# A change to a kernel

A Trainium2 kernel in raw Bass. Each change is traced through the code before it is run; then its result is given, and at the end why.

## The inputs

The reference program's inputs, by name, type and shape:

~~~text
x: float32 [1, 16, 2048, 2048]
L0_conv_weights: float32 [15, 16, 16]
L0_conv_bias: float32 [15]
~~~

## The kernel

This version passes the check below. Lines that stand in the diff are not repeated here, as marked.

~~~python
from contextlib import ExitStack
import numpy as np
import concourse.bass as bass
from concourse import mybir
from concourse.alu_op_type import AluOpType as ALU
F32 = mybir.dt.float32
BF16 = mybir.dt.bfloat16
ACT = mybir.ActivationFunctionType
AX_X = mybir.AxisListType.X
P = 128
C = 16
N = 2048
GROUPS = 8
EPS = 1e-5
BANK = 512
# ... lines 16 to 22 stand in the diff
B = 256
NB = N // B
M_BLOCK = B // Q
M_UNIT = 8
UNIT = M_UNIT * B
UNITS = M_BLOCK // M_UNIT
PIECE = 2 * UNIT
PIECES = UNITS // 2
SB = B // 32
C8 = C // 2
BLOCKS = NB + NB * (NB - 1) // 2
DIAG_BLOCKS = NB
FREE = 2
LEAD = 3
PIECE_DMAS = Q * 16
STRIP_DMAS = SB * 2 * 16
V_DIAG, V_ROW, V_COL, VP = 0, 32, 64, 96
W_DIRECT, W_TURNED = 8, 6
FEEDS = {
    "A": (5, 12, 7),
    "B": (9, 13, 10),
    "D": (0, 3, 1),
    "K": (11, 14, W_DIRECT),
    "K2": (None, None, W_TURNED),
    "DK": (2, 4, None),
# ... lines 48 to 54 stand in the diff
    c1 = p // ROWS1
    out = {k: np.zeros((P, n), np.float32) for k, n in CONSTS.items()}
    per = P // GROUPS
# ... lines 58 to 65 stand in the diff
            out["to_halves"][c * ROWS1, half * H + c * Q:half * H + (c + 1) * Q] = 1.0
    out["eye"][p, p] = 1.0
    for part in range(3):
        for which in range(2):
            for o in range(C):
                row = 32 * part + C * which + o
# ... lines 72 to 77 stand in the diff
        def sb(name, shape, dt=F32):
            return ctx.enter_context(nc.sbuf_tensor(name, shape, dt))
        def sem(name):
            return ctx.enter_context(nc.semaphore(name))
        turned_in = sb("turned_in", [P, SB * C8 * B])
        turned_out = sb("turned_out", [P, SB * C8 * B])
        mixed_in = sb("mixed_in", [P, 2, PIECE])
        result = sb("result", [P, 2 * PIECE + B])
        psum = ctx.enter_context(nc.psum_tensor("psum", [P, 8, BANK], F32))
        mix = sb("mix", [P, P])
        spread = sb("spread", [P, P], BF16)
        along = sb("along", [VP, N], BF16)
        per_row = sb("per_row", [P, N // Q])
        on_diag = sb("on_diag", [H, N // Q])
        along_now = sb("along_now", [VP, 2, B], BF16)
        per_row_now = sb("per_row_now", [P, 2, M_BLOCK])
        mask = sb("mask", [P, Q])
# ... lines 95 to 108 stand in the diff
            const[k] = result[:, at:at + n]
            at += n
        all_consts = result[:, 3 * N:at]
        def table(rows, n):
            nonlocal at
            at += n
            assert at <= 2 * PIECE + B
# ... lines 116 to 122 stand in the diff
        w_lower = table(P, C)
        w_upper = table(P, C)
        ones_row = table(P, P)
# ... lines 126 to 142 stand in the diff
        bias_ready, diag_masked = sem("bias_ready"), sem("diag_masked")
        direct_stored = [sem(f"direct_stored{k}") for k in range(2)]
        turned_stored = [sem(f"turned_stored{k}") for k in range(2)]
        x_m = x.rearrange("c (m q) s -> c m q s", q=Q)
        out_m = out.rearrange("c (m q) s -> c m q s", q=Q)
        def block_of(p):
            return p & (NB - 1), (p + (p >> 3)) & (NB - 1)
        def place(eng, p):
            return tuple(z if isinstance(z, int) else eng.snap(eng.to_reg(z)) for z in block_of(p))
        def half_of(par):
            return H if par == 0 else 0
        def direct_dram(t, at_block, kk, rr):
            r, s = at_block
            return t[:, bass.ds(r * M_BLOCK + kk * 2 * M_UNIT, 2 * M_UNIT), rr, bass.ds(s * B, B)]
        def turned_dram(t, at_block, b, h):
            r, s = at_block
            return t[h * C8:(h + 1) * C8, bass.ds(s * B + b * 32, 32), bass.ds(r * B, B)].rearrange("c s r -> s c r")
        def piece_side(t, slot, rr):
            return t[rr:H:Q, slot * PIECE:(slot + 1) * PIECE].rearrange("p (m s) -> p m s", s=B)
        def strip_side(t, par, b, h):
            lo = half_of(par) + 32 * h
            return t[lo:lo + 32, b * C8 * B:(b + 1) * C8 * B].rearrange("p (c r) -> p c r", c=C8)
        def unit_strips(t, par, k):
            lo = half_of(par)
            v = t[lo:lo + H, :].rearrange("p (b c r) -> p b c r", b=SB, c=C8)
            return v[:, :, :, k * M_UNIT * Q:(k + 1) * M_UNIT * Q].rearrange("p b c (m q) -> p m b c q", q=Q)
        mixed_flat = mixed_in[:, :, :].rearrange("p k n -> p (k n)")
        def unit_cols(k):
            return ((k // 2) % 2) * PIECE + (k % 2) * UNIT
        def wait_if(eng, semaphore, value):
            if not isinstance(value, int) or value > 0:
                eng.wait_ge(semaphore, value)
        block = ctx.enter_context(nc.Block())
        @block.sync
# ... lines 177 to 183 stand in the diff
                    sp.wait_ge(rows_read, i * RING1 + (k + 1))
                    sp.wait_ge(cols_read, i * RING1 + (k + 1))
                    sp.wait_ge(pool_read, i * RING1 + (k + 1))
                    load_tile(i * RING1 + (RING1 + k), k)
            def load_piece(at_block, kk):
                slot = kk % 2
                for rr in range(Q):
                    sp.dma_start(piece_side(mixed_flat, slot, rr), direct_dram(x_m, at_block, kk, rr)).then_inc(direct_loaded[slot], 16)
            def load_strips(at_block, par, bs):
                for b in bs:
                    for h in range(2):
                        sp.dma_start(strip_side(turned_in, par, b, h), turned_dram(x, at_block, b, h)).then_inc(turned_loaded[par], 16)
            first = block_of(0)
# ... lines 197 to 208 stand in the diff
                    sp.wait_ge(mixed, p * UNITS + (2 * kk + 2))
                    if kk < 2:
                        load_piece(here, kk + 2)
                    else:
                        load_piece(following, kk - 2)
            block_loads(0, 0)
            block_loads(1, 1)
            with sp.Fori(1, BLOCKS // 2 - 1) as i:
                block_loads(i * 2, 0)
                block_loads(i * 2 + 1, 1)
            block_loads(BLOCKS - 2, 0)
            block_loads(BLOCKS - 1, 1, last=True)
        @block.gpsimd
        def _(pool):
            nc.gpsimd.memset(pool_sum, 0.0).then_inc(pool_cleared, 1)
            pool.wait_ge(pool_cleared, 1)
            def sum_columns(i):
                for k in range(RING1):
                    pool.wait_ge(tile_loaded[k], i * 16 + 16)
                    wait_if(pool, pool_read, i * RING1 + k)
                    nc.gpsimd.tensor_tensor(pool_sum, pool_sum, tiles[:, k, PE_COLS:N], ALU.add).then_inc(pool_read, 1)
            sum_columns(0)
            with pool.Fori(1, TILES1 // RING1) as i:
                sum_columns(i)
            def store_piece(p, at_block, kk):
                slot = kk % 2
                pool.wait_ge(taken, p * UNITS + (2 * kk + 2 + FREE))
                for rr in range(Q):
                    pool.dma_start(direct_dram(out_m, at_block, kk, rr), piece_side(result, slot, rr)).then_inc(direct_stored[slot], 16)
            def store_strips(at_block, par, bs):
                for b in bs:
                    for h in range(2):
                        pool.dma_start(turned_dram(out, at_block, b, h), strip_side(turned_out, par, b, h)).then_inc(turned_stored[par], 16)
            def block_stores(p, before=None):
                here = place(pool, p)
                behind = None if before is None else place(pool, p - 1)
                if before is not None:
                    pool.wait_ge(taken, p * UNITS + FREE)
                for kk in range(PIECES):
                    if before is not None:
                        store_strips(behind, before, range(3 * kk, min(3 * kk + 3, SB)))
                    store_piece(p, here, kk)
            with pool.Fori(0, DIAG_BLOCKS // 2) as i:
                block_stores(i * 2)
                block_stores(i * 2 + 1)
            block_stores(DIAG_BLOCKS)
            with pool.Fori(DIAG_BLOCKS // 2, BLOCKS // 2 - 1) as i:
                block_stores(i * 2 + 1, 0)
                block_stores(i * 2 + 2, 1)
            block_stores(BLOCKS - 1, 0)
            pool.wait_ge(taken, BLOCKS * UNITS + FREE)
            store_strips(block_of(BLOCKS - 1), 1, range(SB))
            for slot in range(2):
                pool.wait_ge(direct_stored[slot], BLOCKS * PIECES // 2 * PIECE_DMAS)
# ... lines 263 to 270 stand in the diff
                        act.dma_start(w_vec[base:base + C, slot, :], weights[which]).then_inc(weights_loaded, 16)
            for half, (lower, upper) in enumerate(((W_DIRECT, W_TURNED), (W_TURNED, W_DIRECT))):
                for dst, which in ((w_lower, lower), (w_upper, upper)):
# ... lines 274 to 289 stand in the diff
                nc.scalar.copy(along_now[:, par, :], along[:, bass.ds(s * B, B)]).then_inc(bias_ready, 1)
            act.wait_ge(setup_done, 1)
            bias_slices(0, 0)
            def evacuate_block(p, par, last=False):
# ... lines 294 to 299 stand in the diff
                    if k % 2 == 0:
                        wait_if(act, direct_stored[(k // 2) % 2], p * (2 * PIECE_DMAS) + (k // 4) * PIECE_DMAS)
                        wait_if(act, taken, p * UNITS + k)
                    banks = psum[:, 4 * (k % 2):4 * (k % 2) + 4, :].rearrange("p b (m s) -> p (b m) s", s=B)
                    for m in range(M_UNIT):
                        lo = unit_cols(k) + m * B
                        one = nc.scalar.activation(result[:, lo:lo + B], banks[:, m, :], ACT.Identity,
                                                   bias=per_row_now[:, par, k * M_UNIT + m:k * M_UNIT + m + 1])
                    one.then_inc(evacuated, 1)
            evacuate_block(0, 0)
            evacuate_block(1, 1)
            with act.Fori(1, BLOCKS // 2 - 1) as i:
                evacuate_block(i * 2, 0)
                evacuate_block(i * 2 + 1, 1)
            evacuate_block(BLOCKS - 2, 0)
            evacuate_block(BLOCKS - 1, 1, last=True)
# ... lines 316 to 348 stand in the diff
            for rr in range(Q):
# ... lines 350 to 355 stand in the diff
            pe.wait_ge(setup_done, 1)
            def mix_block(p, par):
                for k in range(UNITS):
                    if k == 0:
                        pe.wait_ge(bias_ready, p * 2 + 2)
                    if k % 2 == 0:
                        pe.wait_ge(direct_loaded[(k // 2) % 2], p * (2 * PIECE_DMAS) + (k // 4 + 1) * PIECE_DMAS)
                    pe.wait_ge(turned_ready, p * UNITS + (k + 1))
                    pe.wait_ge(evacuated, p * UNITS + (k + 1))
                    for j in range(4):
                        lo = unit_cols(k) + j * BANK
                        nc.tensor.matmul(psum[:, 4 * (k % 2) + j, :], mix[:, :], mixed_flat[:, lo:lo + BANK],
                                         start=True, stop=False, skip_group_check=True)
                    for j in range(4):
                        one = nc.tensor.matmul(psum[:, 4 * (k % 2) + j, :].rearrange("p (m s) -> p m s", s=B),
                                               spread[0:VP, :],
                                               along_now[:, par, :].unsqueeze(1).to_broadcast([VP, BANK // B, B]),
                                               start=False, stop=True, skip_group_check=True)
                    one.then_inc(mixed, 1)
            with pe.Fori(0, BLOCKS // 2) as i:
                mix_block(i * 2, 0)
                mix_block(i * 2 + 1, 1)
        @block.vector
        def _(dve):
            v = nc.vector
            steps = [0]
            def link(ins):
# ... lines 383 to 395 stand in the diff
                v.tensor_copy(row_mix[:, rr, rr:H:Q], slot_of["A"])
                v.tensor_copy(row_mix[:, rr, H + rr:P:Q], slot_of["B"])
                v.tensor_copy(diag_mix[:, rr, rr:H:Q], slot_of["D"])
            for part in range(3):
                v.tensor_copy(along_mix[:, 32 * part:32 * part + C], slot_of["B"])
                v.tensor_copy(along_mix[:, 32 * part + C:32 * part + 2 * C], slot_of["A"])
            link(v.tensor_tensor(slot_of["K"], slot_of["K"], slot_of["K2"], ALU.add))
            for half in range(2):
                v.tensor_copy(const_mix[:, half * H:(half + 1) * H].rearrange("p (o q) -> p o q", q=Q),
                              slot_of["K"].unsqueeze(2).to_broadcast([VP, C, Q]))
            v.tensor_copy(const_diag_mix.rearrange("p (o q) -> p o q", q=Q),
# ... lines 407 to 441 stand in the diff
            link(v.tensor_tensor(col(12), col(11), col(8), ALU.mult))
            link(v.tensor_scalar(col(13), col(12), -0.5, 1.5, ALU.mult, ALU.add))
# ... lines 444 to 486 stand in the diff
                dve.wait_ge(taken, p * UNITS + (k + FREE))
                v.tensor_tensor(diag_add[:, :, :],
                                on_diag[:, bass.ds(r * M_BLOCK + k * M_UNIT, M_UNIT)].unsqueeze(2).to_broadcast([H, M_UNIT, Q]),
                                mask[0:H, :].unsqueeze(1).to_broadcast([H, M_UNIT, Q]), ALU.mult).then_inc(diag_masked, 1)
                dve.wait_ge(diag_masked, p * UNITS + (k + 1))
                lo = unit_cols(k) + k * M_UNIT * Q
                step = B + Q
                here = result[0:H, lo:lo + M_UNIT * step].rearrange("p (m s) -> p m s", s=step)[:, :, 0:Q]
                v.tensor_tensor(here, here, diag_add[:, :, :], ALU.add).then_inc(taken, 1)
            def turn_back(p, par, k):
                dve.wait_ge(evacuated, p * UNITS + (k + 1 + FREE))
                if k == 0:
                    wait_if(dve, turned_stored[par], p * (STRIP_DMAS // 2) - (DIAG_BLOCKS + par) * (STRIP_DMAS // 2))
                lo = unit_cols(k)
                v.transpose(unit_strips(turned_out, par, k), result[H:P, lo:lo + UNIT]).then_inc(taken, 1)
            def ahead(p, par, k, last):
                if k + LEAD < UNITS:
                    turn(p, par, k + LEAD)
                elif not last:
                    turn(p + 1, 1 - par, k + LEAD - UNITS)
            def finish_block(p, par, diagonal=False, last=False):
                for k in range(UNITS):
                    if diagonal:
                        add_diagonal(p, k)
# ... lines 511 to 518 stand in the diff
            finish_block(DIAG_BLOCKS, 0)
            finish_block(DIAG_BLOCKS + 1, 1)
            with dve.Fori(DIAG_BLOCKS // 2 + 1, BLOCKS // 2 - 1) as i:
                finish_block(i * 2, 0)
                finish_block(i * 2 + 1, 1)
            finish_block(BLOCKS - 2, 0)
            finish_block(BLOCKS - 1, 1, last=True)
def kernel(x, L0_conv_weights, L0_conv_bias):
    import concourse.bacc as bacc
    from concourse.bass_utils import run_bass_kernel_spmd
    nc = bacc.Bacc("TRN2", target_bir_lowering=False, num_devices=1)
    arrays = {
        "in_x": np.ascontiguousarray(x),
        "in_weights": np.ascontiguousarray(L0_conv_weights),
        "in_bias": np.ascontiguousarray(L0_conv_bias),
        "in_consts": constants(),
    }
    aps = {n: nc.dram_tensor(n, a.shape, mybir.dt.from_np(a.dtype), kind="ExternalInput").ap() for n, a in arrays.items()}
    out = nc.dram_tensor("out_0", (1, C, N, N), F32, kind="ExternalOutput").ap()
    program(nc, aps["in_x"].rearrange("a c r s -> (a c) r s"), aps["in_weights"], aps["in_bias"], aps["in_consts"],
            out.rearrange("a c r s -> (a c) r s"))
    r = run_bass_kernel_spmd(nc, [arrays], core_ids=[0])
    return r.results[0]["out_0"]
~~~

## The check

Each version is built for the chip and then run in the instruction-level simulator with its race detector on. The run must end, and the outputs must be finite and agree with the reference within bounds. A version can fail by a data race, a semaphore race, a deadlock, NaN or inf, wrong values, a read of memory that it has not written, or a refusal by the build. The simulator fills memory that was never written with NaN and refuses most reads of bytes that still belong to an earlier tile.

## Change 1, to the kernel above

~~~diff
--- before.py
+++ after.py
@@ -16,7 +16,7 @@
 ROWS1 = P // C
 TILES1 = N // ROWS1
 RING1 = 8
-PE_COLS = 3 * BANK
+PE_COLS = 2 * BANK
 POOL_COLS = N - PE_COLS
 Q = 4
 H = C * Q
@@ -48,7 +48,8 @@
 }
 SLOTS = list(FEEDS)
 SMALL_DMAS = sum(w is not None for f in FEEDS.values() for w in f) + 4 * Q + 1
-CONSTS = {"group": P, "ones": VP, "to_vectors": VP, "to_halves": P, "eye": P, "spread": P, "mask": Q, "mask8": ROWS1}
+CONSTS = {"diag_rows": VP, "mean_rows": VP, "column_rows": VP, "none": VP, "group": P, "to_vectors": VP, "to_halves": P,
+          "eye": P, "spread": P, "mask": Q, "mask8": ROWS1, "unit": 1}
 CONST_COLS = sum(CONSTS.values())
 def constants():
     p = np.arange(P)
@@ -58,8 +59,9 @@
     out["group"][:] = (p[:, None] // per == p[None, :] // per) / per
     for c in range(C):
         mine = c1 == c
-        out["ones"][mine, V_ROW + c] = 1.0
-        out["ones"][mine, V_COL + c] = 1.0
+        out["diag_rows"][mine, V_DIAG + c] = 1.0
+        out["mean_rows"][mine, V_ROW + c] = 1.0
+        out["column_rows"][mine, V_COL + c] = 1.0
         for base in (V_DIAG, V_ROW, V_COL):
             out["to_vectors"][c * ROWS1, base + c] = 1.0
         for half in range(2):
@@ -72,6 +74,8 @@
                 out["spread"][row, which * H + o * Q:which * H + (o + 1) * Q] = 1.0
     out["mask"][p, p % Q] = 1.0
     out["mask8"][p, p % ROWS1] = 1.0
+    out["unit"][:] = 1.0
+    out["unit"][V_COL:V_COL + C] = 1.0 / N
     return np.concatenate([out[k] for k in CONSTS], 1)
 def program(nc, x, weights, bias, consts, out):
     with ExitStack() as ctx:
@@ -95,14 +99,16 @@
         small = sb("small", [P, 64])
         diag_add = sb("diag_add", [H, M_UNIT, Q])
         tiles = turned_out[:, :].rearrange("p (k n) -> p k n", k=RING1)
-        vec = result[0:VP, 0:N]
-        full = result[0:VP, N:2 * N]
-        pool_sum = result[:, N:N + POOL_COLS]
-        row_stats = result[:, N + 512:N + 1024].rearrange("p (t k) -> p t k", k=2)
-        chunk_stats = result[:, N + 1024:N + 1024 + RING1 * 24].rearrange("p (k j f) -> p k j f", k=RING1, f=6)
-        ring_stats = result[:, N + 1280:N + 1280 + 2 * RING1].rearrange("p (k f) -> p k f", f=2)
+        masked_diag = result[:, 0:N]
+        masked_mean = result[:, N:2 * N]
         work = result[:, 2 * N:3 * N]
-        parts = work.bitcast(BF16)
+        pool_sum = work[:, 0:POOL_COLS]
+        row_stats = work[:, 1024:1536].rearrange("p (t k) -> p t k", k=2)
+        chunk_stats = work[:, 1536:1536 + RING1 * 24].rearrange("p (k j f) -> p k j f", k=RING1, f=6)
+        ring_stats = work[:, 1792:1792 + 2 * RING1].rearrange("p (k f) -> p k f", f=2)
+        vec = turned_out[0:VP, 0:N]
+        full = turned_out[0:VP, N:2 * N]
+        middle = turned_out[0:VP, 2 * N:2 * N + N // 2].bitcast(BF16)
         at = 3 * N
         const = {}
         for k, n in CONSTS.items():
@@ -116,7 +122,7 @@
             return result[0:rows, at - n:at]
         row_mix = table(VP, Q * P).rearrange("p (q n) -> p q n", q=Q)
         diag_mix = table(VP, Q * H).rearrange("p (q n) -> p q n", q=Q)
-        along_mix = table(VP, VP)
+        along_mix = work[0:VP, 1824:1824 + VP]
         const_mix = table(VP, P)
         const_diag_mix = table(VP, H)
         w_vec = table(VP, len(SLOTS) * C).rearrange("p (k o) -> p k o", o=C)
@@ -126,17 +132,20 @@
         bias_col = table(P, 1)
         def col(n, rows=P, width=1, base=0):
             return small[base:base + rows, n:n + width]
+        psum_flat = psum[:, :, :].rearrange("p b n -> p (b n)")
         tile_loaded = [sem(f"tile_loaded{k}") for k in range(RING1)]
         rows_read, cols_read, pool_read = sem("rows_read"), sem("cols_read"), sem("pool_read")
         pool_cleared = sem("pool_cleared")
         rows_merged, rows_kept = sem("rows_merged"), sem("rows_kept")
-        consts_loaded, weights_loaded, diag_loaded = sem("consts_loaded"), sem("weights_loaded"), sem("diag_loaded")
+        consts_loaded, weights_loaded = sem("consts_loaded"), sem("weights_loaded")
         zeroed = sem("zeroed")
         dve_step = sem("dve_step")
-        masked_means, vectors_summed, vectors_raw = sem("masked_means"), sem("vectors_summed"), sem("vectors_raw")
+        vectors_masked, vectors_summed, full_copied = sem("vectors_masked"), sem("vectors_summed"), sem("full_copied")
+        along_ready = sem("along_ready")
         mean_ready, mean_summed, spread_ready, var_summed = sem("mean_ready"), sem("mean_summed"), sem("spread_ready"), sem("var_summed")
         var_ready, std_ready, scale_ready, scale_moved = sem("var_ready"), sem("std_ready"), sem("scale_ready"), sem("scale_moved")
         vectors_ready, tables_summed, setup_done = sem("vectors_ready"), sem("tables_summed"), sem("setup_done")
+        scale_kept, means_ready = sem("scale_kept"), sem("means_ready")
         turned_loaded = [sem(f"turned_loaded{k}") for k in range(2)]
         direct_loaded = [sem(f"direct_loaded{k}") for k in range(2)]
         turned_ready, mixed, evacuated, taken = sem("turned_ready"), sem("mixed"), sem("evacuated"), sem("taken")
@@ -177,7 +186,9 @@
         def _(sp):
             def load_tile(t, k):
                 sp.dma_start(tiles[:, k, :], x[:, bass.ds(t * ROWS1, ROWS1), :]).then_inc(tile_loaded[k], 16)
-            for k in range(RING1):
+            load_tile(0, 0)
+            sp.dma_start(all_consts, consts).then_inc(consts_loaded, 16)
+            for k in range(1, RING1):
                 load_tile(k, k)
             with sp.Fori(0, TILES1 // RING1 - 1) as i:
                 for k in range(RING1):
@@ -197,12 +208,14 @@
             load_strips(first, 0, range(SB))
             load_piece(first, 0)
             load_piece(first, 1)
+            load_strips(block_of(1), 1, range(SB))
             def block_loads(p, par, last=False):
                 here, following = place(sp, p), None if last else place(sp, p + 1)
-                if not last:
+                ahead = not last and not (isinstance(p, int) and p == 0)
+                if ahead:
                     wait_if(sp, turned_ready, p * UNITS)
                 for kk in range(PIECES):
-                    if not last and kk < 2:
+                    if ahead and kk < 2:
                         load_strips(following, 1 - par, range(4 * kk, 4 * kk + 4))
                     if last and kk >= 2:
                         continue
@@ -263,8 +276,7 @@
                 pool.wait_ge(turned_stored[slot], (BLOCKS - DIAG_BLOCKS) // 2 * STRIP_DMAS)
         @block.scalar
         def _(act):
-            act.dma_start(all_consts, consts).then_inc(consts_loaded, 16)
-            act.wait_ge(zeroed, 3)
+            act.wait_ge(zeroed, 2)
             for slot, name in enumerate(SLOTS):
                 for base, which in zip((V_DIAG, V_ROW, V_COL), FEEDS[name]):
                     if which is not None:
@@ -274,16 +286,15 @@
                     for rr in range(Q):
                         act.dma_start(dst[half * H + rr:(half + 1) * H:Q, :], weights[which]).then_inc(weights_loaded, 16)
             act.dma_start(bias_col[0:15, :], bias.rearrange("(p a) -> p a", a=1)).then_inc(weights_loaded, 16)
-            flat = x.rearrange("c r s -> c (r s)")
-            act.dma_start(vec[V_DIAG:V_DIAG + C, :], flat[:, 0:(N - 1) * (N + 1) + 1:N + 1],
-                          allow_slow_non_contiguous=True).then_inc(diag_loaded, 16)
-            act.wait_ge(vectors_summed, 1)
-            nc.scalar.copy(vec[V_ROW:V_ROW + C, :].rearrange("p (t k) -> p k t", k=ROWS1),
-                           psum[V_ROW:V_ROW + C, 4:8, :].rearrange("p b (k t) -> p (b k) t", t=TILES1)).then_inc(vectors_raw, 1)
-            nc.scalar.mul(vec[V_COL:V_COL + C, :].rearrange("p (b n) -> p b n", n=BANK),
-                          psum[V_COL:V_COL + C, 0:4, :], 1.0 / N).then_inc(vectors_raw, 1)
             act.wait_ge(var_ready, 1)
             nc.scalar.activation(col(9), col(8), ACT.Sqrt).then_inc(std_ready, 1)
+            act.wait_ge(vectors_summed, 1)
+            act.wait_ge(scale_kept, 1)
+            nc.scalar.activation(vec, psum_flat[0:VP, 0:N], ACT.Identity, bias=col(19, VP), scale=col(18, VP),
+                                 accum_out=col(21, VP)).then_inc(vectors_ready, 1)
+            act.wait_ge(tables_summed, 1)
+            for j in range(4):
+                nc.scalar.copy(full[:, j * BANK:(j + 1) * BANK], psum[0:VP, j, :]).then_inc(full_copied, 1)
             def bias_slices(p, par):
                 r, s = block_of(p)
                 nc.scalar.copy(per_row_now[:, par, :], per_row[:, bass.ds(r * M_BLOCK, M_BLOCK)]).then_inc(bias_ready, 1)
@@ -294,6 +305,8 @@
                 act.wait_ge(bias_ready, p * 2 + 2)
                 for k in range(UNITS):
                     act.wait_ge(mixed, p * UNITS + (k + 1))
+                    if k == 1 and isinstance(p, int) and p == 1:
+                        act.wait_ge(along_ready, 4)
                     if k == 1 and not last:
                         act.wait_ge(evacuated, p * UNITS + FREE)
                         bias_slices(p + 1, 1 - par)
@@ -316,33 +329,42 @@
         @block.tensor
         def _(pe):
             pe.wait_ge(consts_loaded, 16)
-            def column_sums(t, k, first=False):
-                pe.wait_ge(tile_loaded[k], t * 16 + 16)
-                for j in range(PE_COLS // BANK):
-                    one = nc.tensor.matmul(psum[0:VP, j, :], const["ones"], tiles[:, k, j * BANK:(j + 1) * BANK],
-                                           start=first, stop=False, skip_group_check=True)
-                one.then_inc(cols_read, 1)
-            for k in range(RING1):
-                column_sums(0, k, first=(k == 0))
+            def column_sums(i, first=False):
+                for k in range(RING1):
+                    pe.wait_ge(tile_loaded[k], i * 16 + 16)
+                    for j in range(PE_COLS // BANK):
+                        one = nc.tensor.matmul(psum[0:VP, j, :], const["column_rows"], tiles[:, k, j * BANK:(j + 1) * BANK],
+                                               start=(first and k == 0), stop=False, skip_group_check=True)
+                    one.then_inc(cols_read, 1)
+            def place_rows(i):
+                pe.wait_ge(vectors_masked, i + 1)
+                lo = i * (RING1 * ROWS1)
+                for name, masked in (("diag_rows", masked_diag), ("mean_rows", masked_mean)):
+                    nc.tensor.matmul(psum_flat[0:VP, bass.ds(lo, RING1 * ROWS1)], const[name],
+                                     masked[:, bass.ds(lo, RING1 * ROWS1)], start=False, stop=False, skip_group_check=True)
+            for j in range(PE_COLS // BANK, 4):
+                nc.tensor.matmul(psum[0:VP, j, :], const["none"], all_consts[:, 0:BANK], start=True, stop=False,
+                                 skip_group_check=True)
+            column_sums(0, first=True)
             with pe.Fori(1, TILES1 // RING1) as i:
-                for k in range(RING1):
-                    column_sums(i, k)
+                column_sums(i)
+                place_rows(i - 1)
+            place_rows(TILES1 // RING1 - 1)
             pe.wait_ge(pool_read, TILES1)
-            nc.tensor.matmul(psum[0:VP, 3, :], const["ones"], pool_sum, start=True, stop=True)
-            pe.wait_ge(masked_means, 1)
-            for j in range(4):
-                one = nc.tensor.matmul(psum[0:VP, 4 + j, :], const["ones"], work[:, j * BANK:(j + 1) * BANK],
-                                       start=True, stop=True)
+            for j in range(PE_COLS // BANK, 4):
+                one = nc.tensor.matmul(psum[0:VP, j, :], const["column_rows"],
+                                       pool_sum[:, j * BANK - PE_COLS:(j + 1) * BANK - PE_COLS],
+                                       start=False, stop=True, skip_group_check=True)
             one.then_inc(vectors_summed, 1)
-            pe.wait_ge(vectors_raw, 2)
             pe.wait_ge(mean_ready, 1)
-            nc.tensor.matmul(psum[:, 0, 0:1], const["group"], col(0), start=True, stop=True).then_inc(mean_summed, 1)
+            nc.tensor.matmul(psum[:, 4, 0:1], const["group"], col(0), start=True, stop=True).then_inc(mean_summed, 1)
             pe.wait_ge(spread_ready, 1)
-            nc.tensor.matmul(psum[:, 1, 0:1], const["group"], col(6), start=True, stop=True).then_inc(var_summed, 1)
+            nc.tensor.matmul(psum[:, 5, 0:1], const["group"], col(6), start=True, stop=True).then_inc(var_summed, 1)
             pe.wait_ge(scale_ready, 1)
-            nc.tensor.matmul(psum[:, 2, 0:2], const["to_halves"], col(14, width=2), start=True, stop=True)
-            nc.tensor.matmul(psum[0:VP, 3, 0:2], const["to_vectors"], col(14, width=2), start=True, stop=True).then_inc(scale_moved, 1)
+            nc.tensor.matmul(psum[:, 6, 0:2], const["to_halves"], col(14, width=2), start=True, stop=True)
+            nc.tensor.matmul(psum[0:VP, 7, 0:2], const["to_vectors"], col(14, width=2), start=True, stop=True).then_inc(scale_moved, 1)
             pe.wait_ge(vectors_ready, 1)
+            pe.wait_ge(scale_kept, 1)
             vec_m = vec.rearrange("p (m q) -> p q m", q=Q)
             for j in range(4):
                 nc.tensor.matmul(psum[0:VP, j, :], along_mix, vec[:, j * BANK:(j + 1) * BANK], start=True, stop=True)
@@ -350,6 +372,7 @@
                 nc.tensor.matmul(psum[:, 4, :], row_mix[:, rr, :], vec_m[:, rr, :], start=(rr == 0), stop=(rr == Q - 1))
             for rr in range(Q):
                 nc.tensor.matmul(psum[0:H, 5, :], diag_mix[:, rr, :], vec_m[:, rr, :], start=(rr == 0), stop=(rr == Q - 1))
+            pe.wait_ge(means_ready, 1)
             nc.tensor.matmul(psum[:, 6, 0:1], const_mix, col(20, VP), start=True, stop=False)
             nc.tensor.matmul(psum[:, 6, 0:1], ones_row, bias_col, start=False, stop=True)
             nc.tensor.matmul(psum[0:H, 7, 0:1], const_diag_mix, col(20, VP), start=True, stop=True).then_inc(tables_summed, 1)
@@ -383,13 +406,32 @@
                 steps[0] += 1
                 ins.then_inc(dve_step, 1)
                 dve.wait_ge(dve_step, steps[0])
-            v.memset(vec, 0.0).then_inc(zeroed, 1)
             v.memset(w_vec, 0.0).then_inc(zeroed, 1)
             v.memset(bias_col, 0.0).then_inc(zeroed, 1)
             v.memset(ones_row, 1.0)
             v.memset(diag_mix, 0.0)
             link(v.memset(row_mix, 0.0))
             dve.wait_ge(consts_loaded, 16)
+            def row_statistics(i):
+                for k in range(RING1):
+                    dve.wait_ge(tile_loaded[k], i * 16 + 16)
+                    for j in range(4):
+                        v.bn_stats(chunk_stats[:, k, j, :], tiles[:, k, j * BANK:(j + 1) * BANK])
+                    here = bass.ds(i * (RING1 * ROWS1) + k * ROWS1, ROWS1)
+                    v.tensor_tensor(masked_diag[:, here], tiles[:, k, here], const["mask8"], ALU.mult).then_inc(rows_read, 1)
+                dve.wait_ge(rows_read, i * RING1 + RING1)
+                v.memset(col(63), 0.0)
+                for k in range(RING1):
+                    one = v.bn_aggr(ring_stats[:, k, :], chunk_stats[:, k, :, :])
+                one.then_inc(rows_merged, 1)
+                dve.wait_ge(rows_merged, i + 1)
+                v.tensor_copy(row_stats[:, bass.ds(i * RING1, RING1), :], ring_stats[:, :, :]).then_inc(rows_kept, 1)
+                v.tensor_tensor(masked_mean[:, bass.ds(i * (RING1 * ROWS1), RING1 * ROWS1)].rearrange("p (k r) -> p k r", r=ROWS1),
+                                ring_stats[:, :, 0].unsqueeze(2).to_broadcast([P, RING1, ROWS1]),
+                                const["mask8"].unsqueeze(1).to_broadcast([P, RING1, ROWS1]),
+                                ALU.mult).then_inc(vectors_masked, 1)
+                dve.wait_ge(vectors_masked, i + 1)
+            row_statistics(0)
             dve.wait_ge(weights_loaded, SMALL_DMAS * 16)
             slot_of = {name: w_vec[:, n, :] for n, name in enumerate(SLOTS)}
             for rr in range(Q):
@@ -407,35 +449,28 @@
                           slot_of["DK"].unsqueeze(2).to_broadcast([VP, C, Q]))
             v.tensor_copy(spread[:, :], const["spread"])
             link(v.tensor_copy(mask[:, :], const["mask"]))
-            with dve.Fori(0, TILES1 // RING1) as i:
-                for k in range(RING1):
-                    dve.wait_ge(tile_loaded[k], i * 16 + 16)
-                    for j in range(4):
-                        one = v.bn_stats(chunk_stats[:, k, j, :], tiles[:, k, j * BANK:(j + 1) * BANK])
-                    one.then_inc(rows_read, 1)
-                dve.wait_ge(rows_read, i * RING1 + RING1)
-                v.memset(col(63), 0.0)
-                for k in range(RING1):
-                    one = v.bn_aggr(ring_stats[:, k, :], chunk_stats[:, k, :, :])
-                one.then_inc(rows_merged, 1)
-                dve.wait_ge(rows_merged, i + 1)
-                v.tensor_copy(row_stats[:, bass.ds(i * RING1, RING1), :], ring_stats[:, :, :]).then_inc(rows_kept, 1)
+            with dve.Fori(1, TILES1 // RING1) as i:
+                row_statistics(i)
+            def turn(p, par, k, piece_freed=True):
+                if k == 0:
+                    dve.wait_ge(turned_loaded[par], p * (STRIP_DMAS // 2) + (STRIP_DMAS // 2 * (2 - par)))
+                if k % 2 == 0 and piece_freed:
+                    dve.wait_ge(mixed, p * UNITS + k - 2)
+                lo = unit_cols(k)
+                v.transpose(mixed_flat[H:P, lo:lo + UNIT], unit_strips(turned_in, par, k)).then_inc(turned_ready, 1)
             dve.wait_ge(rows_kept, TILES1 // RING1)
-            v.tensor_tensor(work.rearrange("p (k t) -> p k t", k=ROWS1),
-                            row_stats[:, :, 0].unsqueeze(1).to_broadcast([P, ROWS1, TILES1]),
-                            const["mask8"].unsqueeze(2).to_broadcast([P, ROWS1, TILES1]), ALU.mult).then_inc(masked_means, 1)
             link(v.bn_stats(col(24, width=6), row_stats[:, :, 0]))
             link(v.bn_aggr(col(0, width=2), col(24, width=6)))
             link(v.tensor_reduce(col(2), row_stats[:, :, 1], AX_X, ALU.add))
             link(v.scalar_tensor_tensor(col(3), col(2), 1.0 / TILES1, col(1), ALU.mult, ALU.add))
             v.tensor_copy(col(31), col(0)).then_inc(mean_ready, 1)
             dve.wait_ge(mean_summed, 1)
-            link(v.tensor_copy(col(4), psum[:, 0, 0:1]))
+            link(v.tensor_copy(col(4), psum[:, 4, 0:1]))
             link(v.tensor_tensor(col(5), col(0), col(4), ALU.subtract))
             link(v.tensor_tensor(col(7), col(5), col(5), ALU.mult))
             v.tensor_tensor(col(6), col(7), col(3), ALU.add).then_inc(spread_ready, 1)
             dve.wait_ge(var_summed, 1)
-            v.tensor_scalar_add(col(8), psum[:, 1, 0:1], EPS).then_inc(var_ready, 1)
+            v.tensor_scalar_add(col(8), psum[:, 5, 0:1], EPS).then_inc(var_ready, 1)
             dve.wait_ge(std_ready, 1)
             link(v.reciprocal(col(10), col(9)))
             link(v.tensor_tensor(col(11), col(10), col(10), ALU.mult))
@@ -444,43 +479,40 @@
             link(v.tensor_tensor(col(14), col(10), col(13), ALU.mult))
             v.scalar_tensor_tensor(col(15), col(4), -1.0, col(14), ALU.mult, ALU.mult).then_inc(scale_ready, 1)
             dve.wait_ge(scale_moved, 1)
-            v.tensor_copy(col(16, width=2), psum[:, 2, 0:2])
-            link(v.tensor_copy(col(18, VP, 2), psum[0:VP, 3, 0:2]))
-            dve.wait_ge(diag_loaded, 16)
-            link(v.tensor_scalar(vec, vec, col(18, VP), col(19, VP), ALU.mult, ALU.add))
-            link(v.tensor_reduce(col(21, VP), vec, AX_X, ALU.add))
-            link(v.tensor_scalar_mul(col(20, VP), col(21, VP), 1.0 / N))
-            v.tensor_copy(col(20, C, base=V_COL), col(19, C, base=V_COL)).then_inc(vectors_ready, 1)
+            v.tensor_copy(col(16, width=2), psum[:, 6, 0:2])
+            v.tensor_copy(col(19, VP), psum[0:VP, 7, 1:2])
+            v.tensor_tensor(col(18, VP), psum[0:VP, 7, 0:1], const["unit"][0:VP, :], ALU.mult).then_inc(scale_kept, 1)
+            dve.wait_ge(scale_kept, 1)
             for half, w in enumerate((w_lower, w_upper)):
                 link(v.tensor_scalar_mul(w, w, col(16)))
                 link(v.tensor_tensor(mix[:, half * H:(half + 1) * H].rearrange("p (o q) -> p o q", q=Q),
                                      w.unsqueeze(2).to_broadcast([P, C, Q]),
                                      mask[:, :].unsqueeze(1).to_broadcast([P, C, Q]), ALU.mult))
             link(v.tensor_tensor(mix[:, :], mix[:, :], const["eye"], ALU.add))
+            dve.wait_ge(vectors_ready, 1)
+            link(v.tensor_scalar_mul(col(20, VP), col(21, VP), 1.0 / N))
+            v.tensor_copy(col(20, C, base=V_COL), col(19, C, base=V_COL)).then_inc(means_ready, 1)
+            for k in range(LEAD):
+                turn(0, 0, k, piece_freed=False)
             dve.wait_ge(tables_summed, 1)
             v.tensor_copy(col(22), psum[:, 6, 0:1])
             link(v.tensor_copy(col(23, H), psum[0:H, 7, 0:1]))
             v.tensor_scalar_add(per_row[:, :], psum[:, 4, :], col(22))
             v.tensor_scalar_add(on_diag[:, :], psum[0:H, 5, :], col(23, H))
-            link(v.tensor_copy(full.rearrange("p (b n) -> p b n", n=BANK), psum[0:VP, 0:4, :]))
-            high, middle = parts[0:VP, 0:N], parts[0:VP, N:2 * N]
-            link(v.tensor_copy(high, full))
-            link(v.tensor_tensor(full, full, high, ALU.subtract))
-            link(v.tensor_copy(middle, full))
-            link(v.tensor_tensor(full, full, middle, ALU.subtract))
-            v.tensor_copy(along[0:32, :], high[0:32, :])
-            v.tensor_copy(along[32:64, :], middle[32:64, :])
-            link(v.tensor_copy(along[64:96, :], full[64:96, :]))
+            def split(j):
+                cols = slice(j * BANK, (j + 1) * BANK)
+                dve.wait_ge(full_copied, j + 1)
+                link(v.tensor_copy(along[:, cols], full[:, cols]))
+                link(v.tensor_tensor(full[:, cols], full[:, cols], along[:, cols], ALU.subtract))
+                link(v.tensor_copy(middle[:, cols], full[:, cols]))
+                v.tensor_copy(along[32:64, cols], middle[32:64, cols])
+                v.tensor_tensor(along[64:96, cols], full[64:96, cols], middle[64:96, cols], ALU.subtract).then_inc(along_ready, 1)
+                dve.wait_ge(along_ready, j + 1)
+            split(0)
+            dve.wait_ge(full_copied, 4)
             v.memset(col(60), 0.0).then_inc(evacuated, FREE)
             v.memset(col(61), 0.0).then_inc(taken, FREE)
             v.memset(col(62), 0.0).then_inc(setup_done, 1)
-            def turn(p, par, k, piece_freed=True):
-                if k == 0:
-                    dve.wait_ge(turned_loaded[par], p * (STRIP_DMAS // 2) + (STRIP_DMAS // 2 * (2 - par)))
-                if k % 2 == 0 and piece_freed:
-                    dve.wait_ge(mixed, p * UNITS + k - 2)
-                lo = unit_cols(k)
-                v.transpose(mixed_flat[H:P, lo:lo + UNIT], unit_strips(turned_in, par, k)).then_inc(turned_ready, 1)
             def add_diagonal(p, k):
                 r, _ = block_of(p)
                 dve.wait_ge(evacuated, p * UNITS + (k + 1 + FREE))
@@ -511,8 +543,8 @@
                     else:
                         turn_back(p, par, k)
                     ahead(p, par, k, last)
-            for k in range(LEAD):
-                turn(0, 0, k, piece_freed=False)
+            for j in range(1, 4):
+                split(j)
             with dve.Fori(0, DIAG_BLOCKS // 2) as i:
                 finish_block(i * 2, 0, diagonal=True)
                 finish_block(i * 2 + 1, 1, diagonal=True)
~~~

### Trace

1. The diff in order.
- `PE_COLS` goes from 1536 to 1024, so `POOL_COLS` is 1024.
- `CONSTS` drops `ones` and gains `diag_rows`, `mean_rows`, `column_rows`, `none`, `unit`.
- Scratch moves: `masked_diag` and `masked_mean` in `result`; pool and row statistics plus `along_mix` in `work`; `vec`, `full`, `middle` in `turned_out`.
- Semaphores: `diag_loaded`, `masked_means`, `vectors_raw` go; `vectors_masked`, `full_copied`, `along_ready`, `scale_kept`, `means_ready` come.
- SP loads the constants after tile 0, and block 1's strips early.
- ACT builds `vec` in one activation with `accum_out`, and copies `full` by bank.
- PE gains `none` and `place_rows` matmuls; small results move to banks 4-7.
- DVE masks per ring trip, turns three units early, and splits `along` in four chunks.

2. Layout of `result`, in columns. `masked_diag` is 0:2048, `masked_mean` 2048:4096, `work` 4096:6144. The constants total 384+128+96+128+128+128+4+8+1 = 1005, ending at 7149. Tables add 512, 256, 128, 64, 96, 16, 16, 128, 1, ending at 8366 against 8448, so the assert holds. In `work`, `pool_sum` is 0:1024, `row_stats` 1024:1536, `chunk_stats` 1536:1728, `ring_stats` 1792:1808, `along_mix` 1824:1920. Nothing overlaps.

3. Ring trips. The trip-0 order on SP is tile 0, constants, tiles 1-7. DVE waits `consts_loaded, 16` before using `mask8`. For tile t = 8i+k, `here` is 64i+8k: trip 0 covers 0:64, trip 15 covers 960:1024, trip 31 covers 1984:2048. Partition c*8+r holds row 8t+r, and `mask8` picks column 8t+r, which is the diagonal. `masked_mean` spreads `ring_stats[:, k, 0]` the same way, so both vectors come out in natural row order.

4. Are the tile slot and the statistics released too early? `rows_read` is now on the masking multiply, after four `bn_stats` on the same strict-FIFO engine, and DVE waits `i * RING1 + RING1` before `bn_aggr`. `ring_stats` is read after `rows_merged, i + 1`. Its rewrite in the next trip follows `dve.wait_ge(vectors_masked, i + 1)`, which also covers the `rows_kept` copy before it.

5. PSUM accumulation. Banks 2 and 3 get `const["none"]` against `all_consts[:, 0:BANK]`, 512 loaded finite columns, with `start=True`. Zeros are written and bits set on 96 rows, three whole quadrants. Banks 0 and 1 get `start=True` at k=0 of trip 0. The Trainium skill's PSUM page says a matmul without the first flag adds where the bit is set, so every later `start=False` write adds. `place_rows(i)` covers 64 aligned columns, so no write crosses a bank. `column_rows` is zero outside V_COL, and the other two selectors are zero outside their rows, so the sums do not mix. The last trip is `place_rows(31)`, waiting for 32, after which `pool_sum` halves 0:512 and 512:1024 go to banks 2 and 3.

6. Can the ring deadlock? In PE trip 1, `column_sums(1)` needs reloads that need `rows_read`, `cols_read` and `pool_read` from trip 0. Each comes from work already issued. `place_rows(0)` needs `vectors_masked` 1 from `row_statistics(0)`. DVE's following weights wait needs ACT's DMAs, gated by `zeroed, 2`, and exactly two memsets increment it: `w_vec` and `bias_col`. No cycle forms.

7. `vec` overwrites tile slot 0 in `turned_out`. Do all readers finish first? ACT waits `vectors_summed`. PE issued that after `pool_read, TILES1`, its own tile matmuls and `vectors_masked` 32, which comes after DVE's last tile read. All three readers are covered.

8. The activation's inputs. `col(19)` and `col(18)` are filled before `scale_kept`; the multiply takes one PSUM input and one SBUF input. `unit` is 1/N on V_COL rows and 1 elsewhere, replacing the removed `mul(..., 1.0 / N)`. Unused rows have zero scale and zero bias. `accum_out` gives `col(21)` the row sum; the ScalarE page describes this accumulator output, though it does not say how it is cleared between instructions. Its reader waits `vectors_ready, 1`.

9. Bank conflicts. The mean, variance and scale results use banks 4-7, away from ACT's read of 0-3. PE rewrites banks 0-3 after `vectors_ready`. It rewrites 6 and 7 after `scale_kept`, which follows DVE's reads of them. `const_mix` uses `col(20)` after `means_ready`. After `tables_summed`, ACT reads 0-3 and DVE reads 4-7, so the two readers are on different banks.

10. Early turns. SP issues block 0's strips directly after the ring; `turn(0,0,0)` waits for 128*2 = 256 on `turned_loaded[0]`, equal to `STRIP_DMAS`. The targets are `mixed_flat[H:P]`, while direct pieces fill `[0:H]`. Early block-1 strips use partitions 0-63 of `turned_in`, and block 0 uses 64-127. `block_loads(0)` skips them through `ahead`, so parity 1 again totals 256. For block 1 the wait is `turned_ready` 8, as before.

11. Could ACT read an unsplit part of `along`? `split(0)` finishes before `setup_done`. Blocks 0 and 1 have s = 0 and 1, columns 0:512, exactly chunk 0. Block 2's slice is taken inside `evacuate_block(1, 1)` at k=1, behind `act.wait_ge(along_ready, 4)`. The remaining splits need only `full_copied` 4, already met, so DVE cannot hang there.

12. The split's arithmetic and scratch. All 96 rows of `along` receive the high part, the residual is formed with `link`, then rows 32:64 take `middle` and rows 64:96 take the second residual. That is the old three-part decomposition. `full` and `middle` lie at 2048:4096 and 4096:5120 of `turned_out`. The first `turn_back` is at block 8, later on DVE. The late splits do not touch `result`, so ACT's evacuation cannot hit them.

13. Start of the main loop. `dve.wait_ge(full_copied, 4)` precedes the `evacuated`, `taken` and `setup_done` increments, so PE's first mix into banks 0-3 follows ACT's copies. Bank 4-7 reads by DVE also precede `setup_done`. All `result` tables, including `along_mix`, are last read by then.

14. Operand legality. `place_rows` uses a register offset in a PSUM output and a moving operand. The Trainium skill does not say that a matmul forbids it, and the offsets stay aligned. This is the remaining build doubt, together with `accum_out`.

15. Weighing: no fault was followed to failure. The riskiest new access is the late split of `along` beside ACT's slices, closed by `act.wait_ge(along_ready, 4)`. The reuse of `turned_out` for `vec` is closed by `act.wait_ge(vectors_summed, 1)`. The forecast is a pass.

Verdict before the run: it passes the check (chance of passing: 83 in 100).

### Result

The version passed the check.

## Why change 1 passed

A near version failed with a data race:

~~~text
RaceCondition: Single-core race (core 0)
READ(small) without proper synchronization with prior op WRITE(small) which is DVE instruction #1678, but this READ is only synchronized with DVE instructions through #1677.
Prior Instruction I-3081 : DVE TensorCopy wait:S[scale_moved]>=1 out=[dt.float32@small_set+16:[[64, 128], [1, 2]]] in=[dt.float32@psum_set+3072:[[4096, 128], [1, 2]]] 
[cut]
~~~

From that version to this one:

~~~diff
--- before.py
+++ after.py
@@ -483,4 +483,5 @@
             v.tensor_copy(col(19, VP), psum[0:VP, 7, 1:2])
             v.tensor_tensor(col(18, VP), psum[0:VP, 7, 0:1], const["unit"][0:VP, :], ALU.mult).then_inc(scale_kept, 1)
+            dve.wait_ge(scale_kept, 1)
             for half, w in enumerate((w_lower, w_upper)):
                 link(v.tensor_scalar_mul(w, w, col(16)))
~~~

The riskiest place is DVE's own read-back of `small` after the scale is moved. `v.tensor_copy(col(16, width=2), psum[:, 6, 0:2])` carries no increment, as in the old code. Two writes later, `col(18, VP)` is written with `.then_inc(scale_kept, 1)`, and the next line, `dve.wait_ge(scale_kept, 1)`, holds DVE before `v.tensor_scalar_mul(w, w, col(16))`. In the old code, the `link(...)` around the `col(18, VP, 2)` copy gave that wait through `dve_step`.

The near version differs by that one wait. Its message names the writer: I-3081, a DVE TensorCopy after `scale_moved`, writing `small_set+16`, width 2, from `psum_set+3072`, which is bank 6. That is the `col(16)` copy, DVE #1678. The READ was synchronized only through #1677. The message is cut before it names the reader; likely it is the first multiply by `col(16)`.

The deciding rule comes from the message and the repair, whose one added wait is on DVE: a later DVE read needs a wait that covers the earlier DVE write. The Trainium skill's VectorE page agrees that the drain does not make a same-engine read-after-write safe. It also says that one intervening DVE op removed the stale read it measured, and two instructions stand between here. What the near version does on a chip is not run.

The trace in hindsight. The forecast was right. Steps 8 and 9 followed `scale_kept`, but as a gate for ACT and PE. No step asked whether DVE itself waits before `v.tensor_scalar_mul(w, w, col(16))`, so the line that the near version lacks went unchecked, and the riskiest place named in step 15 was another one. The pass shows, for this check, that the build takes what step 14 doubted. The accumulator clearing left open in step 8 gave values within the bounds in the simulator; behaviour on a chip is not run.

To carry over. When a rewrite removes a self-waiting step such as `link(...)` and puts the increment on a later instruction for other engines, check that the same engine also waits on it before it reads the earlier writes.
